# A change to a kernel

A Trainium2 kernel in Tile for eight cores. Each change is traced through the code before it is run; then its result is given, and at the end why.

## The inputs

From the reference program:

~~~python
kernel_name = 'mk_recurrent_d1_jaxref_r8_073b31'
_drawn_inputs = setup_float32
def setup_float32(seed: int=0):
    np.random.seed(seed)
    _w = jnp.asarray
    def _L0_attn_setup():
        import jax, jax.numpy as jnp
        import numpy as np
        D_MODEL = 256
        NHEAD = 16
        LN_EPS = 1e-05
        key = jax.random.key(0)
        ks = jax.random.split(key, 6)
        scale = 1.0 / np.sqrt(D_MODEL)
        return {'x': jax.random.normal(ks[0], (4, 512, D_MODEL), dtype=jnp.float32), 'Wq': jax.random.normal(ks[1], (D_MODEL, D_MODEL), dtype=jnp.float32) * scale, 'Wv': jax.random.normal(ks[2], (D_MODEL, D_MODEL), dtype=jnp.float32) * scale, 'Wg': jax.random.normal(ks[3], (D_MODEL, D_MODEL), dtype=jnp.float32) * scale, 'Wo': jax.random.normal(ks[4], (D_MODEL, D_MODEL), dtype=jnp.float32) * scale, 'beta': jnp.full((NHEAD,), -0.2, dtype=jnp.float32), 'ln_g': jnp.ones((D_MODEL,), dtype=jnp.float32), 'ln_b': jnp.zeros((D_MODEL,), dtype=jnp.float32)}
    _L0_attn_in = _L0_attn_setup()
    def _L0_ffn_setup():
        import jax, jax.numpy as jnp
        import numpy as np
        NUM_EXPERTS = 8
        TOP_K = 2
        key = jax.random.key(0)
        ks = jax.random.split(key, 5)
        B, L, D, H = (2, 256, 256, 512)
        return {'layer_input': jax.random.normal(ks[0], (B, L, D), jnp.float32), 'router_weight': jax.random.normal(ks[1], (NUM_EXPERTS, D), jnp.float32) * 0.02, 'w_in': jax.random.normal(ks[2], (NUM_EXPERTS, 2 * H, D), jnp.float32) * 0.02, 'w_out': jax.random.normal(ks[3], (NUM_EXPERTS, D, H), jnp.float32) * 0.02, 'bias': jax.random.normal(ks[4], (D,), jnp.float32) * 0.02}
    _L0_ffn_in = _L0_ffn_setup()
    _d = {'L0_attn_x': _L0_attn_in['x'], 'L0_attn_Wq': _L0_attn_in['Wq'], 'L0_attn_Wv': _L0_attn_in['Wv'], 'L0_attn_Wg': _L0_attn_in['Wg'], 'L0_attn_Wo': _L0_attn_in['Wo'], 'L0_attn_beta': _L0_attn_in['beta'], 'L0_attn_ln_g': _L0_attn_in['ln_g'], 'L0_attn_ln_b': _L0_attn_in['ln_b'], 'L0_ffn_router_weight': _L0_ffn_in['router_weight'], 'L0_ffn_w_in': _L0_ffn_in['w_in'], 'L0_ffn_w_out': _L0_ffn_in['w_out'], 'L0_ffn_bias': _L0_ffn_in['bias']}
    _x0 = _d['L0_attn_x']
    _d['L0_attn_x'] = jax.random.normal(jax.random.fold_in(jax.random.key(0), 1), (8, 512, 256), dtype=_x0.dtype)
    del _x0
    return _d
def setup_float32(seed=0):
    import zlib
    import numpy as np
    out = dict(_drawn_inputs(seed))
    spreads = {'L0_attn_beta': (-0.20000000298023224, 0.6),
     'L0_attn_ln_g': (1.0, 0.6),
     'L0_attn_ln_b': (0.0, 0.8)}
    factors = {'L0_attn_Wq': 6.976,
     'L0_attn_Wv': 6.883,
     'L0_attn_Wg': 7.312,
     'L0_attn_Wo': 6.877,
     'L0_ffn_router_weight': 8.0,
     'L0_ffn_w_in': 8.0,
     'L0_ffn_w_out': 8.0,
     'L0_ffn_bias': 37.82}
    for name, (base, spread) in spreads.items():
        noise = np.random.default_rng([zlib.crc32(name.encode()), seed]).standard_normal(out[name].shape)
        drawn = base * np.exp(spread * noise) if base else spread * noise
        out[name] = jnp.asarray(drawn.astype(out[name].dtype))
    for name, factor in factors.items():
        out[name] = (out[name] * factor).astype(out[name].dtype)
    return out
def setup_inputs():
    return {k: jnp.asarray(v).astype(jnp.bfloat16) for k, v in setup_float32(0).items()}
~~~

## The kernel

This version passes the check below.

~~~python
from concourse import bass, dve_ops, mybir
import concourse.tile as tile
from concourse.libnrt import PhysicalAddress, get_dma_mask_from_physical, logical_to_physical_core_id
BF = mybir.dt.bfloat16
FP16 = mybir.dt.float16
F32 = mybir.dt.float32
U16 = mybir.dt.uint16
U32 = mybir.dt.uint32
I32 = mybir.dt.int32
ACT = mybir.ActivationFunctionType
OP = mybir.AluOpType
AX = mybir.AxisListType
POOL = mybir.EngineType.Pool
CORES = ("core_a", "core_b", "hbm")
SPLIT = 4
HALF = 256
PIECES = ((0,), (1, 2), (3, 4), (5, 6), (7,))
def input_shard_spec():
    return {
        "L0_attn_x": (CORES, None, None),
        "L0_ffn_w_in": (None, CORES, None),
        "L0_ffn_w_out": (None, "hbm", ("core_a", "core_b")),
    }
def chip_cores(node, logical):
    first = logical - logical % 8
    return [logical_to_physical_core_id(c, node, trn_type="TRN2") for c in range(first, first + 8)]
def kernel(tc: tile.TileContext, ins: dict, outs: list) -> None:
    nc = tc.nc
    with (
        tc.sbuf_pool(name="const", bufs=1) as cp,
        tc.sbuf_pool(name="work", bufs=2) as wp,
        tc.psum_pool(name="ps", bufs=2) as pp,
        tc.psum_pool(name="pab", bufs=2) as pab,
        tc.psum_pool(name="po", bufs=2) as po,
    ):
        K = Kernel(tc, ins, outs[0], cp, wp, pp, pab, po)
        with tc.manual_schedule():
            K.constants()
            with tc.collective(
                replica_groups=[list(range(8))], shared_outs=[w[:] for w in K.wall] + [K.recv[:]], sems=9
            ) as cc:
                K.cc = cc
                K.run()
class Kernel:
    def __init__(self, tc, ins, out, cp, wp, pp, pab, po):
        self.tc, self.nc, self.ins, self.out = tc, tc.nc, ins, out
        self.cp, self.wp, self.pp, self.pab, self.po = cp, wp, pp, pab, po
        self.wall = [self.ct([128, 8, len(p), 384], BF, f"wall{i}") for i, p in enumerate(PIECES)]
        self.recv = self.ct([128, 8, 4, 256], BF, "recv")
    def ct(self, shape, dt, name):
        return self.cp.tile(shape, dt, name=name)
    def constants(self):
        nc, ct, ins = self.nc, self.ct, self.ins
        V, A, G, S = nc.vector, nc.scalar, nc.gpsimd, nc.sync
        x = ins["L0_attn_x"]
        A.preload_act_table(ACT.Silu)
        self.xt = ct([128, 4, 256], BF, "xt")
        for h in range(2):
            S.dma_start(
                out=self.xt[:, 2 * h : 2 * h + 2, :],
                in_=x[0, 256 * h : 256 * h + 256].rearrange("(t p) d -> p t d", p=128),
            )
        self.rw = ct([8, 256], BF, "rw")
        A.dma_start(out=self.rw[:], in_=ins["L0_ffn_router_weight"][:, :])
        self.win = ct([128, 8, 256], BF, "win")
        self.wout = ct([128, 8, 128], BF, "wout")
        for q, lo, hi in ((A, 0, 1), (S, 1, 3), (S, 3, 8)):
            q.dma_start(out=self.win[:, lo:hi, :], in_=ins["L0_ffn_w_in"][lo:hi].rearrange("e f d -> f e d"))
            q.dma_start(out=self.wout[:, lo:hi, :], in_=ins["L0_ffn_w_out"][lo:hi].rearrange("e d h -> d e h"))
        self.W = {}
        for n in ("Wv", "Wq", "Wg", "Wo"):
            self.W[n] = ct([128, 2, 256], BF, n)
            S.dma_start(out=self.W[n][:], in_=ins["L0_attn_" + n].rearrange("(k p) n -> p k n", p=128))
        self.betat = ct([128, 2, 1], BF, "betat")
        self.lng = ct([128, 2, 1], BF, "lng")
        self.lnb = ct([128, 2, 1], BF, "lnb")
        with nc.allow_non_contiguous_dma(reason="small per-channel vectors"):
            for k in range(2):
                S.dma_start(
                    out=self.betat[:, k, :],
                    in_=ins["L0_attn_beta"][8 * k : 8 * k + 8][:, None].to_broadcast([8, 16]),
                )
            S.dma_start(out=self.lng[:], in_=ins["L0_attn_ln_g"].rearrange("(k p o) -> p k o", p=128, o=1))
            S.dma_start(out=self.lnb[:], in_=ins["L0_attn_ln_b"].rearrange("(k p o) -> p k o", p=128, o=1))
        self.biasb = ct([128, 2, 256], BF, "biasb")
        with nc.allow_non_contiguous_dma(reason="one row to every partition"):
            for i in range(2):
                S.dma_start(out=self.biasb[:, i, :], in_=ins["L0_ffn_bias"][None, :].to_broadcast([128, 256]))
        self.step = {}
        for eng, steps in ((nc.tensor, (1, 2)), (A, (1, 2)), (V, (1,))):
            for st in steps:
                self.step[eng.engine, st] = eng.alloc_register(f"step{st}")
                eng.reg_mov(self.step[eng.engine, st], st)
        loose = dict(allow_small_or_imprecise_dtypes=True)
        self.col = col = ct([128, 256], F32, "col")
        par = ct([128, 1], F32, "par")
        pari = ct([128, 1], I32, "pari")
        q16i = ct([128, 128], I32, "q16i")
        self.tok = ct([128, 4], F32, "tok")
        self.base = ct([128, 2, 8], F32, "base")
        G.iota(par[:], [[0, 1]], base=0, channel_multiplier=1, **loose)
        G.iota(col[:], [[1, 256]], base=0, channel_multiplier=0, **loose)
        G.iota(pari[:], [[0, 1]], base=0, channel_multiplier=1)
        G.iota(q16i[:], [[0, 8], [1, 16]], base=0, channel_multiplier=0)
        G.iota(self.tok[:], [[128, 4]], base=0, channel_multiplier=1, **loose)
        G.iota(self.base[:, 1, SPLIT:8], [[512, 8 - SPLIT]], base=512 * SPLIT + HALF, channel_multiplier=0, **loose)
        G.iota(self.base[:, 1, 0:SPLIT], [[512, SPLIT]], base=0, channel_multiplier=0, **loose)
        G.iota(self.base[:, 0, :], [[512, 8]], base=0, channel_multiplier=0, **loose)
        self.base4 = ct([128, 4, 8], F32, "base4")
        G.tensor_copy(
            self.base4[:].rearrange("p (h t) e -> p h t e", h=2),
            self.base[:][:, :, None, :].to_broadcast([128, 2, 2, 8]),
        )
        self.ones = ct([128, 128], BF, "ones")
        V.memset(self.ones[:], 1.0)
        self.avg = ct([128, 128], BF, "avg")
        V.memset(self.avg[:], 1.0 / 256.0)
        self.mhalf = ct([128, 4], F32, "mhalf")
        V.memset(self.mhalf[:], -0.5)
        self.ident = ct([128, 128], BF, "ident")
        V.tensor_scalar(self.ident[:], col[:, 0:128], par[:], None, OP.is_equal)
        self.cen = ct([128, 128], BF, "cen")
        self.mavg = ct([128, 128], BF, "mavg")
        V.memset(self.mavg[:], -1.0 / 256.0)
        V.tensor_tensor(self.cen[:], self.ident[:], self.mavg[:], OP.add)
        self.ltri = ct([128, 128], BF, "ltri")
        V.tensor_scalar(self.ltri[:], col[:, 0:128], par[:], None, OP.is_gt)
        self.colq = ct([128, 32, 8], U16, "colq")
        V.tensor_copy(self.colq[:], col[:, 0:32][:, :, None].to_broadcast([128, 32, 8]))
        self.colc = ct([128, 128, 4], U16, "colc")
        V.tensor_scalar(self.colc[:], col[:, 0:128][:, :, None].to_broadcast([128, 128, 4]), 32.0, None, OP.mult)
        self.tok16 = ct([128, 4], FP16, "tok16")
        V.tensor_copy(self.tok16[:], self.tok[:])
        pqi = ct([128, 2], I32, "pqi")
        V.tensor_scalar(pqi[:, 0:1], pari[:], 15, None, OP.bitwise_and)
        V.tensor_scalar(pqi[:, 1:2], pari[:], 4, None, OP.logical_shift_right)
        pq = ct([128, 2], F32, "pq")
        V.tensor_copy(pq[:], pqi[:])
        self.rep1h = ct([32, 2, 128], FP16, "rep1h")
        V.tensor_scalar(self.rep1h[:, 0, :], q16i[0:32, :], par[0:32, :], None, OP.is_equal)
        V.tensor_scalar(self.rep1h[:, 1, :], q16i[0:32, :], 16.0, par[0:32, :], OP.add, OP.is_equal)
        self.idx = ct([128, 8, 33], U16, "idx")
        V.memset(self.idx[:, :, 32:33], 0)
        self.idx0 = ct([128, 33], U16, "idx0")
        V.memset(self.idx0[:, 32:33], 0)
        self.idc = ct([128, 2, 33], U16, "idc")
        V.memset(self.idc[:, :, 32:33], 0)
        self.osb = [ct([128, 512], U32, f"osb{i}") for i in range(3)]
        for o in self.osb:
            G.memset(o[:], 0)
        self.rep1 = ct([128, 128], BF, "rep1")
        G.tensor_scalar(self.rep1[:], q16i[:], pq[:, 0:1], None, OP.is_equal)
        self.rep16 = ct([128, 128], BF, "rep16")
        G.tensor_scalar(self.rep16[:], q16i[:], pq[:, 0:1], 16.0, OP.is_equal, OP.mult)
        self.amask = ct([128, 8], F32, "amask")
        G.tensor_scalar(self.amask[:], col[:, 0:8], pq[:, 1:2], None, OP.is_equal)
    def share(self, i):
        nc, cc = self.nc, self.cc
        es = PIECES[i]
        ps = self.pab.tile([128, len(es), 384], BF, name="wps", tag="ab"[i % 2])
        for n, e in enumerate(es):
            for k in range(2):
                nc.tensor.transpose(
                    ps[:, n, k * 128 : k * 128 + 128], self.win[:, e, k * 128 : k * 128 + 128], self.ident[:]
                )
            nc.tensor.transpose(ps[:, n, 256:384], self.wout[:, e, :], self.ident[:])
        mine = self.ct([128, len(es), 384], BF, f"mine{i}")
        def copy():
            nc.scalar.copy(mine[:], ps[:])
        def send():
            inc = cc.remote_dma_broadcast_einops(
                self.wall[i][:].rearrange("p r e f -> p r (e f)"),
                mine[:].rearrange("p e f -> p (e f)"),
                remote_sem=cc.sems[i],
                repeat="R p f -> S p R f",
            )
            cc.wait_inc(cc.sems[i], inc, acquire=[self.wall[i][:]])
        return copy, send
    def run(self):
        tc, nc, cc, ct, wp, pp, pab, po = self.tc, self.nc, self.cc, self.ct, self.wp, self.pp, self.pab, self.po
        V, A, T, G, S = nc.vector, nc.scalar, nc.tensor, nc.gpsimd, nc.sync
        xt, ident, ones, avg, col, W = self.xt, self.ident, self.ones, self.avg, self.col, self.W
        st = ct([128, 4, 6], F32, "st")
        mv = ct([128, 4, 2], F32, "mv")
        rwT = ct([128, 2, 16], BF, "rwT")
        psr = pp.tile([128, 2, 16], BF, name="psr", tag="ps")
        for k in range(2):
            T.transpose(psr[:, k, 0:8], self.rw[:, k * 128 : k * 128 + 128], ident[0:8, 0:8])
        V.tensor_copy(rwT[:, :, 0:8], psr[:, :, 0:8])
        for t in range(4):
            V.bn_stats(out=st[:, t, :], in_=xt[:, t, :])
        xT = ct([128, 2, 512], BF, "xT")
        for h in range(2):
            ps = po.tile([128, 2, 256], BF, name="tps", tag="po")
            for t in (2 * h, 2 * h + 1):
                for k in range(2):
                    c = t % 2 * 128
                    T.transpose(ps[:, k, c : c + 128], xt[:, t, k * 128 : k * 128 + 128], ident[:])
            A.copy(xT[:, :, 256 * h : 256 * h + 256], ps[:])
        wsum_ps = pp.tile([128, 8], F32, name="wsum_ps", tag="ps")
        for k in range(2):
            T.matmul(wsum_ps[:], ones[:], rwT[:, k, 0:8], start=k == 0, stop=k == 1)
        wsum = ct([128, 8], F32, "wsum")
        V.tensor_copy(wsum[:], wsum_ps[:])
        lp = pp.tile([128, 4, 8], F32, name="lp", tag="ps")
        for t in range(4):
            for k in range(2):
                T.matmul(lp[:, t, :], xT[:, k, t * 128 : t * 128 + 128], rwT[:, k, 0:8], start=k == 0, stop=k == 1)
        s0 = self.share(0)
        for t in range(4):
            V.bn_aggr(out=mv[:, t, :], in_=st[:, t, :])
        ve = ct([128, 4], F32, "ve")
        V.tensor_scalar(ve[:], mv[:, :, 1], 1e-5, None, OP.add)
        rstd = ct([128, 4], F32, "rstd")
        G.tensor_tensor(rstd[:], ve[:], self.mhalf[:], OP.pow)
        muw = ct([128, 4, 8], F32, "muw")
        V.tensor_tensor(
            muw[:], mv[:, :, 0:1].to_broadcast([128, 4, 8]), wsum[:][:, None, :].to_broadcast([128, 4, 8]), OP.mult
        )
        for f in s0:
            f()
        s1 = self.share(1)
        idle = [pp.tile([128, 128], F32, name="idle", tag="ps")]
        def warm(n):
            for _ in range(n):
                T.matmul(idle[-1][:], ones[:], ones[:], start=True, stop=True)
        lg = ct([128, 4, 8], F32, "lg")
        V.tensor_tensor(lg[:], lp[:], muw[:], OP.subtract)
        top = ct([128, 4, 8], F32, "top")
        tix = ct([128, 4, 8], U32, "tix")
        for t in range(4):
            V.max(out=top[:, t, :], in_=lg[:, t, :])
        for t in range(4):
            V.max_index(tix[:, t, :], top[:, t, :], lg[:, t, :])
        xn = ct([128, 4, 256], BF, "xn")
        nmr = ct([128, 4], F32, "nmr")
        def norm(t):
            V.tensor_scalar(xn[:, t, :], xt[:, t, :], mv[:, t, 0:1], rstd[:, t : t + 1], OP.subtract, OP.mult)
        V.scalar_tensor_tensor(nmr[:], mv[:, :, 0], -1.0, rstd[:], OP.mult, OP.mult)
        M = ct([128, 2, 4, 8], BF, "M")
        V.tensor_tensor(
            M[:],
            tix[:, :, 0:2].rearrange("p t i -> p i t")[:, :, :, None].to_broadcast([128, 2, 4, 8]),
            col[:, 0:8][:, None, None, :].to_broadcast([128, 2, 4, 8]),
            OP.is_equal,
        )
        Ms = ct([128, 4, 8], BF, "Ms")
        V.tensor_tensor(Ms[:], M[:, 0], M[:, 1], OP.add)
        norm(3)
        for t in range(3):
            if t == 1:
                G.tensor_scalar(xn[:, t, :], xt[:, t, :], mv[:, t, 0:1], rstd[:, t : t + 1], OP.subtract, OP.mult)
                s1[0]()
                s1[1]()
            else:
                A.activation(xn[:, t, :], xt[:, t, :], ACT.Identity, scale=rstd[:, t : t + 1], bias=nmr[:, t : t + 1])
        pos = po.tile([128, 4, 8], F32, name="pos", tag="po")
        T.matmul(pos[:], self.ltri[:], Ms[:], start=True, stop=False)
        T.matmul(pos[:, 1::2, :], ones[:], Ms[:, 0::2, :], start=False, stop=False)
        for t in range(2):
            T.matmul(
                pos[:, 2:4, 0:SPLIT],
                ones[:],
                Ms[:, t : t + 1, 0:SPLIT].to_broadcast([128, 2, SPLIT]),
                start=False,
                stop=t == 1,
            )
        cps = po.tile([128, 2, 8], F32, name="cps", tag="po")
        for t in range(4):
            T.matmul(cps[:, t // 2, :], ones[:], Ms[:, t, :], start=t % 2 == 0, stop=t % 2 == 1)
        s2 = self.share(2)
        psl = ct([128, 4, 8], F32, "psl")
        V.tensor_tensor(psl[:], pos[:], self.base4[:], OP.add)
        nh = ct([128, 2, 8], F32, "nh")
        V.tensor_copy(nh[:], cps[:])
        cnt = ct([1, SPLIT + 2 * (8 - SPLIT)], I32, "cnt")
        most = ct([1, 8], F32, "most")
        run = ct([128, 2, 8], F32, "run")
        adj = ct([128, 2, 8], F32, "adj")
        offs = ct([1, 3, 8], I32, "offs")
        ms = ct([128, 2, 4, 8], F32, "ms")
        V.tensor_tensor(ms[:], M[:], psl[:][:, None, :, :].to_broadcast([128, 2, 4, 8]), OP.mult)
        G.tensor_tensor(most[:], nh[0:1, 0, :], nh[0:1, 1, :], OP.add)
        G.tensor_scalar(cnt[:, 0:SPLIT], most[:, 0:SPLIT], 1.0, 512.0, OP.max, OP.min)
        G.tensor_scalar(
            cnt[:, SPLIT:].rearrange("o (h e) -> o h e", h=2), nh[0:1, :, SPLIT:8], 1.0, 256.0, OP.max, OP.min
        )
        sli = ct([128, 8], U16, "sli")
        with nc.allow_low_precision("whole numbers below 4096"):
            V.tensor_reduce(sli[:], ms[:].rearrange("p i t e -> p (i t) e"), AX.X, OP.add)
        cq = ct([128, 2, 8], U16, "cq")
        V.tensor_scalar(cq[:, 1, :], sli[:], 31, None, OP.bitwise_and)
        V.tensor_scalar(cq[:, 0, :], sli[:], 4064, None, OP.bitwise_and)
        oh1 = ct([128, 32, 8], FP16, "oh1")
        V.tensor_tensor(oh1[:], cq[:, 1:2, :].to_broadcast([128, 32, 8]), self.colq[:], OP.is_equal)
        ohq = ct([128, 32, 8], FP16, "ohq")
        ohc = [ct([128, 128, 4], FP16, f"ohc{i}") for i in range(2)]
        for i in range(2):
            V.tensor_tensor(
                ohc[i][:], cq[:, 0:1, 4 * i : 4 * i + 4].to_broadcast([128, 128, 4]), self.colc[:], OP.is_equal
            )
            if not i:
                V.tensor_tensor(
                    ohq[:].rearrange("p q (i t) -> p q i t", i=2),
                    oh1[:].rearrange("p q (i t) -> p q i t", i=2),
                    self.tok16[:][:, None, None, :].to_broadcast([128, 32, 2, 4]),
                    OP.mult,
                )
        tab = ct([128, 512], U32, "tab")
        xnT = tab[:].bitcast(BF).rearrange("p (s k) -> p s k", k=2)
        tps = [po.tile([128, 512], BF, name="tps", tag="po") for _ in range(2)]
        for t in (3, 0, 1, 2):
            for k in range(2):
                T.transpose(tps[k][:, t * 128 : t * 128 + 128], xn[:, t, k * 128 : k * 128 + 128], ident[:])
        for k in range(2):
            A.copy(xnT[:, :, k], tps[k][:])
        s2[0]()
        s4 = self.share(4)
        s4[0]()
        def proj(w, m, pool=pp, tag="ps"):
            ps = pool.tile([128, 512], F32, name="proj", tag=tag)
            for k in range(2):
                T.matmul(ps[:], W[w][:, k, m * 128 : m * 128 + 128], xnT[:, :, k], start=k == 0, stop=k == 1)
            return ps
        lam = ct([128, 2], F32, "lam")
        lngf = ct([128, 2], F32, "lngf")
        lnbf = ct([128, 2], F32, "lnbf")
        lamh = ct([128, 2], F32, "lamh")
        def loads(eng, ap, most):
            _, vs = nc.values_load_multi_w_load_instructions(
                ap,
                engines=[eng.engine],
                min_val=0,
                max_val=most,
                skip_runtime_bounds_check_because="counts of rows, at most a part's, clamped where they are written",
            )
            return vs
        halves = [(e, None) for e in range(SPLIT)] + [(e, h) for h in range(2) for e in range(SPLIT, 8)]
        def dyn(eng, steps):
            vs = loads(eng, cnt[0:1, 0:SPLIT], 512) + loads(eng, cnt[0:1, SPLIT:], HALF)
            n = {st: self.step[eng.engine, st] for st in (1, 2) if (eng.engine, st) in self.step}
            regs, both = {}, []
            for (e, h), r in zip(halves, vs):
                regs[e, h] = []
                for st in steps:
                    reg = eng.shape_register(len(both))
                    regs[e, h].append(reg)
                    both.append((reg, [(n[st], r)] + [(n[1], n[1])] * 3))
            def move(lo, hi):
                for i in range(lo, min(hi, len(both)), 4):
                    eng.move_shape([b[0] for b in both[i : i + 4]], [b[1] for b in both[i : i + 4]])
            return regs, move
        ixp = pp.tile([32, 128], F32, name="ixp", tag="ps")
        for it in range(8):
            T.matmul(ixp[:], ohq[:, :, it], ohc[it // 4][:, :, it % 4], start=it == 0, stop=it == 7)
        ixh = ct([32, 128], FP16, "ixh")
        V.tensor_copy(ixh[:], ixp[:])
        v0 = proj("Wv", 0)
        ixr = pab.tile([128, 2, 128], F32, name="ixr", tag="b")
        for u in range(2):
            T.matmul(ixr[:, u, :], self.rep1h[:, u, :], ixh[:], start=True, stop=True)
        s3 = self.share(3)
        pregs, pmove = dyn(T, (1, 2))
        pmove(0, 8)
        g0 = proj("Wg", 0, po, "po")
        ixv = ixr[:].rearrange("p u (e c) -> p e c u", e=8)
        V.tensor_copy(self.idx0[:, 0:32].rearrange("p (c u) -> p c u", u=2), ixv[:, 0])
        V.tensor_copy(self.idx[:, 1:8, 0:32].rearrange("p e (c u) -> p e c u", u=2), ixv[:, 1:8])
        xgs = []
        for e in range(8):
            xg = ct([128, 516], U32, f"xg{e}")
            G.indirect_copy(xg[:], tab[:], self.idx[:, e, :] if e else self.idx0[:], i_know_this_is_slow=True)
            xgs.append(xg[:].bitcast(BF).rearrange("p (s k) -> p s k", k=2))
            if not e:
                s2[1]()
                s3[0]()
            elif e == 2:
                s3[1]()
                s4[1]()
        y = ct([128, 2, 512], BF, "y")
        gT = ct([128, 2, 512], BF, "gT")
        sts = ct([128, 2, 512], F32, "sts")
        sq = ct([128, 2, 512], BF, "sq")
        z = ct([128, 2, 512], BF, "z")
        ry = ct([128, 4], F32, "ry")
        s = ct([128, 4, 256], BF, "s")
        gm = ct([128, 4], F32, "gm")
        gn = ct([128, 4], F32, "gn")
        WG = ct([128, 2, 256], BF, "WG")
        WB = ct([128, 2, 256], BF, "WB")
        oT = [ct([128, 3 * HALF], U32, f"oT{h}") for h in range(2)]
        state = {}
        def scan(m, v):
            for c in range(0, 512, 128):
                V.tensor_tensor_scan(
                    sts[:, m, c : c + 128],
                    lam[:, m : m + 1].to_broadcast([128, 128]),
                    v[:, c : c + 128],
                    sts[:, m, c - 1 : c] if c else 0.0,
                    OP.mult,
                    OP.add,
                )
                yield
        pmove(8, 99)
        (aregs, amove), (vregs, vmove) = dyn(A, (1, 2)), dyn(V, (1,))
        amove(0, 99)
        vmove(0, 99)
        A.activation(lamh[:], self.betat[:, :, 0], ACT.Tanh, scale=0.5)
        A.activation(gT[:, 0, :], g0[:], ACT.Silu)
        V.tensor_scalar(lam[:], lamh[:], 0.5, 0.5, OP.mult, OP.add)
        def weights(e):
            for i, p in enumerate(PIECES):
                if e in p:
                    return self.wall[i][:, :, p.index(e), :]
        def begin(u):
            act = wp.tile([128, 4, 512], BF, name="act")
            state[u] = act, weights(u[0]), *pregs[u], *aregs[u], *vregs[u]
        def rows_of(u, ap):
            return ap if u[1] is None else ap[:, HALF * u[1] : HALF * u[1] + HALF]
        def into(u, j):
            e, h = u
            act, w, p1, p2, a1, a2, v1 = state[u]
            if h is None:
                a = pab.tile([128, 512], F32, name="a")[:]
                b = pab.tile([128, 512], F32, name="b")[:]
            else:
                ab = pab.tile([128, 2, HALF], F32, name="ab", tag="ab"[j % 2])
                a, b = ab[:, 0, :], ab[:, 1, :]
            for r, ps in ((j, a), (4 + j, b)):
                for k in range(2):
                    T.matmul(
                        ps.shape_from_register(p1),
                        w[:, r, k * 128 : k * 128 + 128],
                        rows_of(u, xgs[e][:, 0:512, k]).shape_from_register(p2),
                        start=k == 0,
                        stop=k == 1,
                    )
            sa = rows_of(u, wp.tile([128, 512], BF, name="sa")[:])
            A.activation(sa.shape_from_register(a1), a.shape_from_register(a1), ACT.Silu)
            V.custom_op(
                dve_ops.TENSOR_TENSOR_REDUCE,
                out=rows_of(u, act[:, j, :]).shape_from_register(v1),
                in0=sa.shape_from_register(v1),
                in1=b.shape_from_register(v1),
                s0=0.0,
                s1=1.0,
            )
        def ocopy(e, h):
            src = 0 if not h else HALF if e >= SPLIT else state["g"][2][e]
            G.tensor_copy(oT[h][:, bass.ds(state["g"][h][e], HALF)], self.osb[e % 3][:, bass.ds(src, HALF)])
        def outof(u, m):
            e, h = u
            act, w, p1, p2, a1, a2, v1 = state[u]
            o = rows_of(u, po.tile([128, 512], F32, name="o", tag="po")[:])
            for j in range(4):
                T.matmul(
                    o.shape_from_register(p1),
                    w[:, 2 * j + m, 256:384],
                    rows_of(u, act[:, j, :]).shape_from_register(p1),
                    start=j == 0,
                    stop=j == 3,
                )
            osb = self.osb[e % 3][:].bitcast(BF).rearrange("p (s k) -> p s k", k=2)[:, :, m]
            A.activation(rows_of(u, osb).shape_from_register(a2), o.shape_from_register(a1), ACT.Copy)
            if m == 1:
                if not e:
                    state["g"] = [loads(G, offs[0:1, i, :], n) for i, n in enumerate((512, 512, HALF))]
                for i in range(2) if h is None else (h,):
                    ocopy(e, i)
        def steps():
            def half(op, out, a, b):
                for c in range(0, 512, 256):
                    op.tensor_tensor(out[:, c : c + 256], a[:, c : c + 256], b[:, c : c + 256], OP.mult)
                    yield
            sc = scan(0, v0)
            next(sc)
            yield
            next(sc)
            q0 = proj("Wq", 0)
            yield
            next(sc)
            yield
            next(sc)
            yield
            yield from half(V, y[:, 0, :], q0, sts[:, 0, :])
            g1 = proj("Wg", 1)
            for h in range(2):
                V.tensor_tensor_scan(run[:, h, :], ones[:, 0:8], nh[:, h, :], 0.0, OP.mult, OP.add)
            G.tensor_tensor(adj[:], run[:], nh[:], OP.subtract)
            G.tensor_copy(offs[:, 0:2, :], adj[0:1, :, :])
            G.tensor_copy(offs[:, 2, :], nh[0:1, 0, :])
            G.tensor_copy(lngf[:], self.lng[:, :, 0])
            G.tensor_copy(lnbf[:], self.lnb[:, :, 0])
            df = ct([128, 4], F32, "df")
            th = ct([128, 4], F32, "th")
            G.tensor_tensor(df[:], top[:, :, 0], top[:, :, 1], OP.subtract)
            G.tensor_tensor(df[:], df[:], rstd[:], OP.mult)
            yield
            A.activation(gT[:, 1, :], g1[:], ACT.Silu)
            v1 = proj("Wv", 1)
            yield
            sc = scan(1, v1)
            next(sc)
            yield
            next(sc)
            q1 = proj("Wq", 1)
            yield
            next(sc)
            G.tensor_tensor(adj[:, 1, 0:SPLIT], adj[:, 1, 0:SPLIT], nh[:, 0, 0:SPLIT], OP.subtract)
            G.tensor_tensor(adj[:], adj[:], self.base[:], OP.subtract)
            pc = ct([128, 4, 8], F32, "pc")
            G.tensor_tensor(
                pc[:].rearrange("p (h t) e -> p h t e", h=2),
                psl[:].rearrange("p (h t) e -> p h t e", h=2),
                adj[:][:, :, None, :].to_broadcast([128, 2, 2, 8]),
                OP.add,
            )
            A.activation(th[:], df[:], ACT.Tanh, scale=0.5)
            yield
            next(sc)
            mc = ct([128, 2, 4, 8], F32, "mc")
            G.tensor_tensor(mc[:], M[:], pc[:][:, None, :, :].to_broadcast([128, 2, 4, 8]), OP.mult)
            G.tensor_scalar(gm[:], th[:], 0.5, 0.5, OP.mult, OP.add)
            G.tensor_scalar(gn[:], th[:], -0.5, 0.5, OP.mult, OP.add)
            yield
            yield from half(V, y[:, 1, :], q1, sts[:, 1, :])
            def centre(m):
                yc = pp.tile([128, 512], F32, name="yc", tag="ps")
                for k in range(2):
                    T.matmul(yc[:], (self.cen if k == m else self.mavg)[:], y[:, k, :], start=k == 0, stop=k == 1)
                return yc
            def scaled(out, by):
                for k in range(2):
                    A.activation(out[:, k, :], W["Wo"][:, k, :], ACT.Copy, scale=by[:, k : k + 1])
                    yield
            yc0 = centre(0)
            slc = ct([128, 8], I32, "slc")
            with nc.allow_low_precision("whole numbers below 2048"):
                V.tensor_reduce(slc[:], mc[:].rearrange("p i t e -> p (i t) e"), AX.X, OP.add)
            yield
            A.activation(sq[:, 0, :], yc0[:], ACT.Square)
            yc1 = centre(1)
            yield from half(V, z[:, 0, :], yc0, gT[:, 0, :])
            A.activation(sq[:, 1, :], yc1[:], ACT.Square)
            qc = ct([128, 2, 8], I32, "qc")
            V.tensor_scalar(qc[:, 0, :], slc[:], 4, None, OP.logical_shift_right)
            V.tensor_scalar(qc[:, 1, :], slc[:], 15, None, OP.bitwise_and)
            ca = ct([128, 2, 8, 8], BF, "ca")
            yield
            V.tensor_tensor(
                ca[:].rearrange("p c a b -> p (c a) b"),
                qc[:].rearrange("p c a -> p (c a)")[:, :, None].to_broadcast([128, 16, 8]),
                self.amask[:][:, None, :].to_broadcast([128, 16, 8]),
                OP.mult,
            )
            yield
            yield from half(V, z[:, 1, :], yc1, gT[:, 1, :])
            yield from scaled(WG, lngf)
            vps = pp.tile([128, 4], F32, name="vps", tag="ps")
            for t in range(4):
                for k in range(2):
                    T.matmul(
                        vps[:, t : t + 1], sq[:, k, t * 128 : t * 128 + 128], avg[:, 0:1], start=k == 0, stop=k == 1
                    )
            yield from scaled(WB, lnbf)
            vy = ct([128, 4], F32, "vy")
            V.tensor_scalar(vy[:], vps[:], 1e-5, None, OP.add)
            G.tensor_tensor(ry[:], vy[:], self.mhalf[:], OP.pow)
            icp = pp.tile([128, 64], F32, name="icp", tag="ps")
            T.matmul(icp[:], self.rep16[:], ca[:, 0].rearrange("p a b -> p (a b)"), start=True, stop=False)
            T.matmul(icp[:], self.rep1[:], ca[:, 1].rearrange("p a b -> p (a b)"), start=False, stop=True)
            yield
            V.tensor_copy(
                self.idc[:, :, 0:32].rearrange("p h (i s) -> p i h s", i=2),
                icp[:].rearrange("p (i h s) -> p i h s", i=2, h=2),
            )
            yield
            for t in range(4):
                s12 = pp.tile([128, 2, 256], F32, name="s12", tag="ps")
                for i, (l, w) in enumerate(((z, WG), (gT, WB))):
                    for k in range(2):
                        T.matmul(s12[:, i, :], l[:, k, t * 128 : t * 128 + 128], w[:, k, :], start=k == 0, stop=k == 1)
                yield
                s2s = wp.tile([128, 256], BF, name="s2s")
                A.copy(s2s[:], s12[:, 1, :])
                V.scalar_tensor_tensor(s[:, t, :], s12[:, 0, :], ry[:, t : t + 1], s2s[:], OP.mult, OP.add)
                yield
        att = steps()
        def step():
            next(att, None)
        fin = ct([128, 4, 256], BF, "fin")
        w = [ct([128, 256], F32, f"w{t}") for t in range(4)]
        us = [ct([128, 256], BF, f"u{t}") for t in range(4)]
        ogs, rows = {}, {}
        def gather(h):
            og = ct([128, 516], U32, f"og{h}")
            G.indirect_copy(og[:], oT[h][:, 0:512], self.idc[:, h, :], i_know_this_is_slow=True)
            ogs[h] = og[:].bitcast(BF)[:, 0:1024].rearrange("p (s k) -> p s k", k=2)
        def bias(t):
            r = rows[t] = pp.tile([128, 2, 256], F32, name="rows", tag="ps")
            T.matmul(
                r[:].rearrange("p i d -> p (i d)"),
                ident[:],
                self.biasb[:].rearrange("p i d -> p (i d)"),
                start=True,
                stop=False,
            )
        def back(t):
            h, t2 = divmod(t, 2)
            r = rows[t]
            for i in range(2):
                for k in range(2):
                    c = HALF * i + 128 * t2
                    T.matmul(
                        r[:, i, k * 128 : k * 128 + 128],
                        ogs[h][:, c : c + 128, k],
                        ident[:],
                        start=False,
                        stop=i == 1 and k == 1,
                    )
        def first(t):
            A.activation(w[t][:], rows[t][:, 0, :], ACT.Copy, scale=gm[:, t : t + 1])
        def both(t):
            V.scalar_tensor_tensor(w[t][:], rows[t][:, 1, :], gn[:, t : t + 1], w[t][:], OP.mult, OP.add)
        def silu(t):
            A.activation(us[t][:], w[t][:], ACT.Silu)
        def last(t):
            V.tensor_tensor(us[t][:], us[t][:], s[:, t, :], OP.mult)
            V.tensor_tensor(fin[:, t, :], us[t][:], xt[:, t, :], OP.add)
        combine = {
            7: (lambda: bias(0),),
            8: (lambda: bias(1),),
            9: (lambda: back(0),),
            10: (lambda: back(1),),
            13: (lambda: first(0),),
            14: (lambda: first(1),),
        }
        prev = None
        for n, u in enumerate(halves):
            begin(u)
            for j in range(4):
                into(u, j)
                step()
                for f in combine.get(4 * (n - 8) + j, ()) if n >= 8 else ():
                    f()
                at = 1 if n < SPLIT or prev == (7, 0) else 2
                if prev and j in (at, at + 1):
                    outof(prev, j - at)
                    if prev == (7, 0) and j == at + 1:
                        gather(0)
            prev = u
        for _ in att:
            pass
        both(0)
        both(1)
        idle.append(pab.tile([128, 128], F32, name="idle", tag="a"))
        warm(6)
        outof(prev, 0)
        outof(prev, 1)
        gather(1)
        bias(2)
        bias(3)
        warm(10)
        for t in range(2):
            silu(t)
        for t in range(2):
            last(t)
        back(2)
        first(2)
        back(3)
        first(3)
        both(2)
        silu(2)
        both(3)
        last(2)
        silu(3)
        last(3)
        self.send(range(4), fin)
        recv, out = self.recv, self.out
        with tc.If(nc.sync.partition_id() == 0):
            for ts in ((0, 1), (2, 3)):
                S.dma_start(
                    out=out[0, 128 * ts[0] : 128 * ts[-1] + 128, :].rearrange("(t p) d -> p t d", p=128),
                    in_=fin[:, ts[0] : ts[-1] + 1, :],
                )
                for t in ts:
                    S.dma_start(
                        out=out[1:8, t * 128 : t * 128 + 128, :].rearrange("r p d -> p r d"), in_=recv[:, 1:8, t, :]
                    )
    def send(self, tiles, fin):
        tc, cc, recv = self.tc, self.cc, self.recv
        n = 128 if all(chip_cores(0, c) == chip_cores(1, c) for c in range(128)) else 256
        for arm in tc.SwitchCoreId([POOL], n=n):
            rank = arm.logical % 8
            peers = chip_cores(arm.node_id_4 & 1, arm.logical)
            if rank:
                for t in tiles:
                    dst = PhysicalAddress.from_phys(peers[0])
                    cc.remote_dma(
                        recv[:, rank, t, :],
                        fin[:, t, :],
                        remote_sem=cc.sems[5 + t],
                        pid=dst.pnc,
                        routing_id=dst.rid,
                        dma_engine_mask=get_dma_mask_from_physical(arm.pa.phys, peers[0]),
                    )
            elif tiles[-1] == 3:
                tot = sum(get_dma_mask_from_physical(p, peers[0]).bit_count() for p in peers[1:])
                for t in range(4):
                    cc.wait_inc(cc.sems[5 + t], tot, acquire=[recv[:, :, t, :]])
~~~

## The check

Each version is built for the chip and then run in the instruction-level simulator with its race detector on. The run must end, and the outputs must be finite and agree with the reference within bounds. A version can fail by a data race, a semaphore race, a deadlock, NaN or inf, wrong values, a read of memory that it has not written, or a refusal by the build. The simulator fills memory that was never written with NaN and refuses most reads of bytes that still belong to an earlier tile. Tile gives a tile its slot at its first write; tiles of one tag take their slots in the order in which the code first writes them, while other ready work may be reordered; a deadlock over slots is found when the kernel is built.

## Change 1, to the kernel above

~~~diff
--- before.py
+++ after.py
@@ -70,6 +70,7 @@
         self.W = {}
         for n in ("Wv", "Wq", "Wg", "Wo"):
             self.W[n] = ct([128, 2, 256], BF, n)
+        for n in ("Wv",):
             S.dma_start(out=self.W[n][:], in_=ins["L0_attn_" + n].rearrange("(k p) n -> p k n", p=128))
         self.betat = ct([128, 2, 1], BF, "betat")
         self.lng = ct([128, 2, 1], BF, "lng")
@@ -219,6 +220,9 @@
         )
         for f in s0:
             f()
+        for n in ("Wq", "Wg", "Wo"):
+            G.memset(W[n][0:1, 0, 0:1], 0)
+            S.dma_start(out=W[n][:], in_=self.ins["L0_attn_" + n].rearrange("(k p) n -> p k n", p=128))
         s1 = self.share(1)
         idle = [pp.tile([128, 128], F32, name="idle", tag="ps")]
         def warm(n):
@@ -254,6 +258,7 @@
                 s1[1]()
             else:
                 A.activation(xn[:, t, :], xt[:, t, :], ACT.Identity, scale=rstd[:, t : t + 1], bias=nmr[:, t : t + 1])
+        warm(7)
         pos = po.tile([128, 4, 8], F32, name="pos", tag="po")
         T.matmul(pos[:], self.ltri[:], Ms[:], start=True, stop=False)
         T.matmul(pos[:, 1::2, :], ones[:], Ms[:, 0::2, :], start=False, stop=False)
@@ -312,11 +317,10 @@
         for t in (3, 0, 1, 2):
             for k in range(2):
                 T.transpose(tps[k][:, t * 128 : t * 128 + 128], xn[:, t, k * 128 : k * 128 + 128], ident[:])
+        s2[0]()
         for k in range(2):
             A.copy(xnT[:, :, k], tps[k][:])
-        s2[0]()
         s4 = self.share(4)
-        s4[0]()
         def proj(w, m, pool=pp, tag="ps"):
             ps = pool.tile([128, 512], F32, name="proj", tag=tag)
             for k in range(2):
@@ -353,16 +357,18 @@
         ixp = pp.tile([32, 128], F32, name="ixp", tag="ps")
         for it in range(8):
             T.matmul(ixp[:], ohq[:, :, it], ohc[it // 4][:, :, it % 4], start=it == 0, stop=it == 7)
+        s3 = self.share(3)
+        s3[0]()
+        s4[0]()
+        A.activation(lamh[:], self.betat[:, :, 0], ACT.Tanh, scale=0.5)
         ixh = ct([32, 128], FP16, "ixh")
         V.tensor_copy(ixh[:], ixp[:])
-        v0 = proj("Wv", 0)
         ixr = pab.tile([128, 2, 128], F32, name="ixr", tag="b")
         for u in range(2):
             T.matmul(ixr[:, u, :], self.rep1h[:, u, :], ixh[:], start=True, stop=True)
-        s3 = self.share(3)
+        v0 = proj("Wv", 0)
         pregs, pmove = dyn(T, (1, 2))
         pmove(0, 8)
-        g0 = proj("Wg", 0, po, "po")
         ixv = ixr[:].rearrange("p u (e c) -> p e c u", e=8)
         V.tensor_copy(self.idx0[:, 0:32].rearrange("p (c u) -> p c u", u=2), ixv[:, 0])
         V.tensor_copy(self.idx[:, 1:8, 0:32].rearrange("p e (c u) -> p e c u", u=2), ixv[:, 1:8])
@@ -373,7 +379,8 @@
             xgs.append(xg[:].bitcast(BF).rearrange("p (s k) -> p s k", k=2))
             if not e:
                 s2[1]()
-                s3[0]()
+                G.tensor_copy(lngf[:], self.lng[:, :, 0])
+                G.tensor_copy(lnbf[:], self.lnb[:, :, 0])
             elif e == 2:
                 s3[1]()
                 s4[1]()
@@ -405,8 +412,6 @@
         (aregs, amove), (vregs, vmove) = dyn(A, (1, 2)), dyn(V, (1,))
         amove(0, 99)
         vmove(0, 99)
-        A.activation(lamh[:], self.betat[:, :, 0], ACT.Tanh, scale=0.5)
-        A.activation(gT[:, 0, :], g0[:], ACT.Silu)
         V.tensor_scalar(lam[:], lamh[:], 0.5, 0.5, OP.mult, OP.add)
         def weights(e):
             for i, p in enumerate(PIECES):
@@ -472,25 +477,43 @@
                 for c in range(0, 512, 256):
                     op.tensor_tensor(out[:, c : c + 256], a[:, c : c + 256], b[:, c : c + 256], OP.mult)
                     yield
+            def scaled():
+                for out, by in ((WG, lngf), (WB, lnbf)):
+                    for k in range(2):
+                        A.activation(out[:, k, :], W["Wo"][:, k, :], ACT.Copy, scale=by[:, k : k + 1])
+                        yield
+            def half(op, out, a, b):
+                for c in range(0, 512, 256):
+                    op.tensor_tensor(out[:, c : c + 256], a[:, c : c + 256], b[:, c : c + 256], OP.mult)
+                    yield
+            wo = scaled()
             sc = scan(0, v0)
             next(sc)
             yield
             next(sc)
             q0 = proj("Wq", 0)
             yield
-            next(sc)
-            yield
-            next(sc)
-            yield
-            yield from half(V, y[:, 0, :], q0, sts[:, 0, :])
-            g1 = proj("Wg", 1)
             for h in range(2):
                 V.tensor_tensor_scan(run[:, h, :], ones[:, 0:8], nh[:, h, :], 0.0, OP.mult, OP.add)
             G.tensor_tensor(adj[:], run[:], nh[:], OP.subtract)
             G.tensor_copy(offs[:, 0:2, :], adj[0:1, :, :])
             G.tensor_copy(offs[:, 2, :], nh[0:1, 0, :])
-            G.tensor_copy(lngf[:], self.lng[:, :, 0])
-            G.tensor_copy(lnbf[:], self.lnb[:, :, 0])
+            yield
+            next(sc)
+            yield
+            next(sc)
+            yield
+            next(wo)
+            yield
+            y0 = half(V, y[:, 0, :], q0, sts[:, 0, :])
+            next(y0)
+            yield
+            next(y0)
+            g0 = proj("Wg", 0)
+            yield
+            A.activation(gT[:, 0, :], g0[:], ACT.Silu)
+            yield
+            g1 = proj("Wg", 1)
             df = ct([128, 4], F32, "df")
             th = ct([128, 4], F32, "th")
             G.tensor_tensor(df[:], top[:, :, 0], top[:, :, 1], OP.subtract)
@@ -503,6 +526,8 @@
             next(sc)
             yield
             next(sc)
+            yield
+            next(wo)
             q1 = proj("Wq", 1)
             yield
             next(sc)
@@ -518,64 +543,71 @@
             A.activation(th[:], df[:], ACT.Tanh, scale=0.5)
             yield
             next(sc)
+            next(wo)
             mc = ct([128, 2, 4, 8], F32, "mc")
             G.tensor_tensor(mc[:], M[:], pc[:][:, None, :, :].to_broadcast([128, 2, 4, 8]), OP.mult)
             G.tensor_scalar(gm[:], th[:], 0.5, 0.5, OP.mult, OP.add)
             G.tensor_scalar(gn[:], th[:], -0.5, 0.5, OP.mult, OP.add)
             yield
             yield from half(V, y[:, 1, :], q1, sts[:, 1, :])
+            next(wo)
+            yield
+            yield
             def centre(m):
                 yc = pp.tile([128, 512], F32, name="yc", tag="ps")
                 for k in range(2):
                     T.matmul(yc[:], (self.cen if k == m else self.mavg)[:], y[:, k, :], start=k == 0, stop=k == 1)
                 return yc
-            def scaled(out, by):
-                for k in range(2):
-                    A.activation(out[:, k, :], W["Wo"][:, k, :], ACT.Copy, scale=by[:, k : k + 1])
-                    yield
             yc0 = centre(0)
             slc = ct([128, 8], I32, "slc")
             with nc.allow_low_precision("whole numbers below 2048"):
                 V.tensor_reduce(slc[:], mc[:].rearrange("p i t e -> p (i t) e"), AX.X, OP.add)
             yield
             A.activation(sq[:, 0, :], yc0[:], ACT.Square)
+            z0 = half(V, z[:, 0, :], yc0, gT[:, 0, :])
             yc1 = centre(1)
-            yield from half(V, z[:, 0, :], yc0, gT[:, 0, :])
+            next(z0)
+            yield
+            next(z0)
+            yield
             A.activation(sq[:, 1, :], yc1[:], ACT.Square)
-            qc = ct([128, 2, 8], I32, "qc")
-            V.tensor_scalar(qc[:, 0, :], slc[:], 4, None, OP.logical_shift_right)
-            V.tensor_scalar(qc[:, 1, :], slc[:], 15, None, OP.bitwise_and)
-            ca = ct([128, 2, 8, 8], BF, "ca")
-            yield
-            V.tensor_tensor(
-                ca[:].rearrange("p c a b -> p (c a) b"),
-                qc[:].rearrange("p c a -> p (c a)")[:, :, None].to_broadcast([128, 16, 8]),
-                self.amask[:][:, None, :].to_broadcast([128, 16, 8]),
-                OP.mult,
-            )
-            yield
-            yield from half(V, z[:, 1, :], yc1, gT[:, 1, :])
-            yield from scaled(WG, lngf)
+            z1 = half(V, z[:, 1, :], yc1, gT[:, 1, :])
+            next(z1)
+            yield
+            next(z1)
+            yield
             vps = pp.tile([128, 4], F32, name="vps", tag="ps")
             for t in range(4):
                 for k in range(2):
                     T.matmul(
                         vps[:, t : t + 1], sq[:, k, t * 128 : t * 128 + 128], avg[:, 0:1], start=k == 0, stop=k == 1
                     )
-            yield from scaled(WB, lnbf)
+            yield
             vy = ct([128, 4], F32, "vy")
             V.tensor_scalar(vy[:], vps[:], 1e-5, None, OP.add)
             G.tensor_tensor(ry[:], vy[:], self.mhalf[:], OP.pow)
-            icp = pp.tile([128, 64], F32, name="icp", tag="ps")
-            T.matmul(icp[:], self.rep16[:], ca[:, 0].rearrange("p a b -> p (a b)"), start=True, stop=False)
-            T.matmul(icp[:], self.rep1[:], ca[:, 1].rearrange("p a b -> p (a b)"), start=False, stop=True)
-            yield
-            V.tensor_copy(
-                self.idc[:, :, 0:32].rearrange("p h (i s) -> p i h s", i=2),
-                icp[:].rearrange("p (i h s) -> p i h s", i=2, h=2),
+            qc = ct([128, 2, 8], I32, "qc")
+            V.tensor_scalar(qc[:, 0, :], slc[:], 4, None, OP.logical_shift_right)
+            V.tensor_scalar(qc[:, 1, :], slc[:], 15, None, OP.bitwise_and)
+            yield
+            ca = ct([128, 2, 8, 8], BF, "ca")
+            V.tensor_tensor(
+                ca[:].rearrange("p c a b -> p (c a) b"),
+                qc[:].rearrange("p c a -> p (c a)")[:, :, None].to_broadcast([128, 16, 8]),
+                self.amask[:][:, None, :].to_broadcast([128, 16, 8]),
+                OP.mult,
             )
             yield
             for t in range(4):
+                if t == 1:
+                    icp = pp.tile([128, 64], F32, name="icp", tag="ps")
+                    T.matmul(icp[:], self.rep16[:], ca[:, 0].rearrange("p a b -> p (a b)"), start=True, stop=False)
+                    T.matmul(icp[:], self.rep1[:], ca[:, 1].rearrange("p a b -> p (a b)"), start=False, stop=True)
+                    yield
+                    V.tensor_copy(
+                        self.idc[:, :, 0:32].rearrange("p h (i s) -> p i h s", i=2),
+                        icp[:].rearrange("p (i h s) -> p i h s", i=2, h=2),
+                    )
                 s12 = pp.tile([128, 2, 256], F32, name="s12", tag="ps")
                 for i, (l, w) in enumerate(((z, WG), (gT, WB))):
                     for k in range(2):
@@ -619,7 +651,10 @@
                         stop=i == 1 and k == 1,
                     )
         def first(t):
-            A.activation(w[t][:], rows[t][:, 0, :], ACT.Copy, scale=gm[:, t : t + 1])
+            if t < 2:
+                V.tensor_scalar(w[t][:], rows[t][:, 0, :], gm[:, t : t + 1], None, OP.mult)
+            else:
+                A.activation(w[t][:], rows[t][:, 0, :], ACT.Copy, scale=gm[:, t : t + 1])
         def both(t):
             V.scalar_tensor_tensor(w[t][:], rows[t][:, 1, :], gn[:, t : t + 1], w[t][:], OP.mult, OP.add)
         def silu(t):
@@ -632,8 +667,6 @@
             8: (lambda: bias(1),),
             9: (lambda: back(0),),
             10: (lambda: back(1),),
-            13: (lambda: first(0),),
-            14: (lambda: first(1),),
         }
         prev = None
         for n, u in enumerate(halves):
@@ -651,8 +684,9 @@
             prev = u
         for _ in att:
             pass
-        both(0)
-        both(1)
+        for t in range(2):
+            first(t)
+            both(t)
         idle.append(pab.tile([128, 128], F32, name="idle", tag="a"))
         warm(6)
         outof(prev, 0)
@@ -663,7 +697,6 @@
         warm(10)
         for t in range(2):
             silu(t)
-        for t in range(2):
             last(t)
         back(2)
         first(2)
~~~

### Trace

1. Hunks in order.
 - `constants` now loads only `Wv`.
 - `run`, after `s0`: `G.memset(W[n][0:1, 0, 0:1], 0)` and an S load for Wq, Wg, Wo.
 - `warm(7)` before `pos`: PE writes `idle[0]`, tag "ps".
 - `s2[0]()` moves before the `xnT` copies; `s4[0]()` moves later.
 - `share(3)`, `s3[0]`, `s4[0]` and the `lamh` Tanh go after `ixp`; `ixr` now precedes `v0`.
 - The `po` tile for `g0` is dropped.
 - `lngf`/`lnbf` copies move into the gather loop.
 - `steps()` is reordered: `wo`, `y0`, `z0`, `z1` generators, `g0` in tag "ps", `icp` inside the `t == 1` trip.
 - `first(0)`/`first(1)` go to V and leave `combine`; `silu`/`last` share one loop.

2. Weights. Who writes Wq, Wg, Wo before their first read? The one-element memset is followed by a full-tile DMA, `out=W[n][:]`, so all 256x256 values land. The two writes overlap at partition 0, and Tile tracks that write after write, so the DMA waits for G. The first readers are `proj("Wq", 0)` at step 2 of `att`, `proj("Wg", 0)` at step 8 and the `Wo` scaling at step 6, all traced later. `W` is `self.W`, filled with all four tiles in `constants`. G reaches the memset after `rstd`, which needs only V's `ve`. Wv is loaded as before.

3. PSUM size. `pp` has one tag with two slots, `pab` has a and b with two each, `po` has two: 8 banks of 2 KiB. No tag is new, and `idle` at [128,128] F32 is 512 bytes.

4. Tag "ps", early part: psr, wsum_ps, lp, idle, ixp, v0, q0. idle needs psr and wsum_ps's alternation: its predecessor by two is wsum_ps, read by the `wsum` copy. ixp needs lp, read by `lg` before. v0 needs idle, which only PE writes and nothing touches after `warm(7)`, since a later append redirects `idle[-1]`. q0 needs ixp, read by the `ixh` copy. All releases are traced before the write that needs them.

5. Tag b: s1, s3, ixr, then `into`'s tiles. ixr needs s1, whose A copy ran at `t == 1`. The first b of `into` needs s3, copied by `s3[0]`; the next needs ixr, read by the two idx copies. Tag a: s0, s2, s4, then `into`; s4 needs s0 (copied), the first a needs s2 (copied by the moved call), the second needs s4, copied before any `into`. Does A stall on PE in a circle? `s3[0]` waits for transposes placed after the `ixp` matmuls, which need V's one-hots; those need nothing that A issues after it. The `xnT` copies precede these on A, so `v0` has its input.

6. Sends. `s2[1]` runs at e = 0, `s3[1]` and `s4[1]` at e = 2; each `mine` is written by an earlier copy. The order of sends and semaphore indices is unchanged.

7. Tag "ps" inside `steps()`: v0, q0, g0, g1, v1, q1, yc0, yc1, vps, s12(0), icp, s12(1..3).
 - g0 needs v0: four `next(sc)` run, at steps 1, 2, 4, 5.
 - g1 needs q0: `next(y0)` runs twice, and a `half` generator issues c = 0 on the first and c = 256 on the second.
 - v1 needs g0, read by the gT[0] Silu. q1 needs g1, read by the gT[1] Silu.
 - yc0 needs v1: its four scans are at steps 12, 13, 15, 16. yc1 needs q1, read by both y1 halves.
 - vps needs yc0: `sq[0]` and both z0 halves. s12(0) needs yc1: `sq[1]` and both z1 halves.
 - icp needs vps, read by `vy`. s12(1) needs s12(0), read by A and V. s12(2) needs icp, read by the idc copy.

8. `wo` has four yields and four `next` calls (steps 6, 14, 16, 19), in the order WG k0, WG k1, WB k0, WB k1, so none raises StopIteration. The s12 matmuls start at step 29, after all four. `lngf` and `lnbf` are written in the gather loop, before step 6, as tiles already created.

9. The dangerous question: do rows(0) and rows(1) take both "ps" slots before the s12 tiles are finished? They are not released until `both(0)`, `both(1)`, after the att drain, so an s12 traced after them would be a circle. Yields counted: y0 ends at 8, gT[0] Silu 9, g1 10, v1 11, q1 14, y1 17-18, the two extra yields 19-20, yc0 21, z0 22-23, z1 24-25, vps 26, qc 27, ca 28. Then t = 0: 29, 30; t = 1: icp 31, s12 32, end 33; t = 2: 34, 35; t = 3: 36, 37. `bias(0)` is at index 7, n = 9, j = 3, the 40th step call; `bias(1)` the 41st. The attention ends three calls earlier, so the slots are free.

10. Gather. `self.idc[:, :, 0:32]` is written during step 32. `gather(0)` runs with prev == (7, 0), n = 8, j = 2, after the 35th step call. Column 32 is memset in `constants`. `back(0)` is at n = 10, j = 1, after it.

11. Offsets. `state["g"]` is loaded at n = 1, j = 2, after seven step calls; `offs` is written in step 3 from `adj`, before step 15 subtracts `nh` and `base`. The values are as before.

12. `first(0)` on V: one PSUM input, a [128,1] fp32 scalar `gm` in SBUF, an SBUF output; legal by the Trainium skill's PSUM page, which bars only a second PSUM tensor input. `both` then reads `w[t]` on V with Tile's wait. Inside `steps` the loop names `l, w` stay local, so run's `w` list is intact. rows(0) and rows(1) are read before `bias(2)` needs their slots.

13. Remaining dependences: `z` reads gT[0] after step 9 and gT[1] after step 11; `lam` reads `lamh`, written earlier on A; `yc0` matmuls read y[0] and y[1], complete at 8 and 18; `ca` reads qc from step 27; `last` reads `s[:, 0:2]`, produced before the drain ends.

14. Weighing: no fault followed from any step. The riskiest place is the late s12/icp use of tag "ps" against the held rows; the count in step 9 (last yield 37 against `7: (lambda: bias(0),)` at call 40) closes it. The forecast is a pass.

Verdict before the run: it passes the check (chance of passing: 91 in 100).

### Result

The version passed the check.

## Why change 1 passed

A near version read memory that it had not written, or went out of bounds:

~~~text
concourse.bass_interp.WorkerFailure: Worker process crashed during simulation: 1 (exit code 1), 2 (exit code 1), 4 (exit code 1), 5 (exit code 1), 7 (exit code 1), 8 (exit code 1)
Worker 1 raised RuntimeError: Attempt to read data for sbuf tensor offs_344 (id: 78) accessed memory that's uninitialized
(The other workers' errors are in this exception's `raised`, and on stderr.)
~~~

From that version to this one (the hunks that bear on the fault; 14 others are left out):

~~~diff
--- before.py
+++ after.py
@@ -487,17 +492,6 @@
             yield
             next(sc)
-            g0 = proj("Wg", 0)
-            yield
-            A.activation(gT[:, 0, :], g0[:], ACT.Silu)
-            yield
-            next(sc)
             q0 = proj("Wq", 0)
             yield
-            next(sc)
-            yield
-            next(wo)
-            yield
-            yield from half(V, y[:, 0, :], q0, sts[:, 0, :])
-            g1 = proj("Wg", 1)
             for h in range(2):
                 V.tensor_tensor_scan(run[:, h, :], ones[:, 0:8], nh[:, h, :], 0.0, OP.mult, OP.add)
@@ -505,4 +499,20 @@
             G.tensor_copy(offs[:, 0:2, :], adj[0:1, :, :])
             G.tensor_copy(offs[:, 2, :], nh[0:1, 0, :])
+            yield
+            next(sc)
+            yield
+            next(sc)
+            yield
+            next(wo)
+            yield
+            y0 = half(V, y[:, 0, :], q0, sts[:, 0, :])
+            next(y0)
+            yield
+            next(y0)
+            g0 = proj("Wg", 0)
+            yield
+            A.activation(gT[:, 0, :], g0[:], ACT.Silu)
+            yield
+            g1 = proj("Wg", 1)
             df = ct([128, 4], F32, "df")
             th = ct([128, 4], F32, "th")
~~~

The easiest place to break was `offs`. It is read by `loads(G, offs[0:1, i, :], n)` in `outof((0, None), 1)`, which runs at n = 1, j = 2. By then `step()` has been called 4 + 3 = 7 times, so the writes must be traced in the first seven segments of `steps()`.

Here `G.tensor_copy(offs[:, 0:2, :], adj[0:1, :, :])` and `G.tensor_copy(offs[:, 2, :], nh[0:1, 0, :])` run in segment 3, the segment after the one that ends with `q0 = proj("Wq", 0)`. In the starting kernel they ran in segment 7, the last that still serves.

The near version put `g0`, its Silu, `next(wo)` and both y[0] halves in front of them. Its segments were: scan; scan and g0; Silu; scan and q0; scan; `next(wo)`; two halves; then `g1`, `run` and `offs` in segment 9. The load was therefore traced two calls before the write, and no dependence could put the write first. The message names exactly that tile: `offs_344`, "accessed memory that's uninitialized". The rule comes from the code's trace order, and the message confirms it.

The other tight count also holds: `bias(0)` takes its "ps" slot at call 40, after the attention's last segment, 37.

The trace in hindsight. The forecast was right. Step 11 decided it: seven calls before the load, `offs` written in segment 3. Step 14 named the "ps" slots as the riskiest place, while the near run failed at `offs`.

Step 2 is false at "needs only V's `ve`": `rstd` also reads `self.mhalf`, which V's memset wrote. Step 12 is false at "bars only a second PSUM tensor input": the PSUM page also demands element alignment and forbids bank collisions. Neither alters the outcome.

The other counts hold when redone: calls 35, 40 and 41, segments 32 and 37, and four `next(wo)`. The pass settles the doubts about slots and late-loaded weights in the build and the simulator; the chip was not run.

To carry over. When work is reordered inside a generator that a loop advances one `step()` at a time, count the segment that writes each tile against the call after which the loop body reads it, as with `offs` and its load after call seven.
